# A change to a kernel

A Trainium2 kernel in raw Bass. Each change is traced through the code before it is run; then its result is given, and at the end why.

## The inputs

From the reference program:

~~~python
kernel_name = 'mk_adj_resnorm_d1_adj_512_ba9077'
_drawn_inputs = setup_inputs
def setup_inputs(seed: int = 0):
    np.random.seed(seed)
    _w = jnp.asarray
    def _rec_inputs():
        import jax
        import jax.numpy as jnp
        _gk = jax.random.key(seed)
        x = 7.22e-05 + 1 * jax.random.normal(jax.random.fold_in(_gk, 1), (128, 64, 512), jnp.float32)
        _a = jax.random.bernoulli(jax.random.fold_in(_gk, 2), 0.125, (64, 64))
        _a = jnp.logical_or(_a, jnp.swapaxes(_a, -1, -2))
        _a = jnp.logical_or(_a, jnp.eye(64, dtype=bool))
        adj = _a.astype(jnp.int32)
        return x, adj
    x, adj = _rec_inputs()
    def _L0_gnn_setup():
        import jax, jax.numpy as jnp
        import numpy as np
        LEAKY_ALPHA = 0.01
        NEG_INF = -1000000000.0
        LN_EPS = 1e-05
        def _gat_heads(x, adj, W, a):
            O = W.shape[-1]
            Wh = jnp.einsum('bnf,hfo->bhno', x, W)
            f1 = jnp.einsum('bhno,ho->bhn', Wh, a[:, :O])
            f2 = jnp.einsum('bhno,ho->bhn', Wh, a[:, O:])
            e = f1[:, :, :, None] + f2[:, :, None, :]
            e = jnp.where(e > 0, e, LEAKY_ALPHA * e)
            e = jnp.where(adj[None, None] > 0, e, NEG_INF)
            attn = jax.nn.softmax(e, axis=-1)
            return jnp.einsum('bhnm,bhmo->bhno', attn, Wh)
        key = jax.random.key(seed)
        ks = jax.random.split(key, 10)
        B, N, F_in, F_hid, H, F_out, D_ff = (8, 2048, 512, 512, 4, 512, 512)
        s = 0.05
        return {'enc_inputs': jax.random.normal(ks[0], (B, N, F_in), jnp.float32), 'adj': jax.random.randint(ks[1], (N, N), 0, 2, jnp.int32), 'W_heads': jax.random.normal(ks[2], (H, F_in, F_hid), jnp.float32) * s, 'a_heads': jax.random.normal(ks[3], (H, 2 * F_hid), jnp.float32) * s, 'W_out': jax.random.normal(ks[4], (H * F_hid, F_out), jnp.float32) * s, 'a_out': jax.random.normal(ks[5], (2 * F_out,), jnp.float32) * s, 'w1': jax.random.normal(ks[6], (F_out, D_ff), jnp.float32) * s, 'b1': jnp.zeros((D_ff,), jnp.float32), 'w2': jax.random.normal(ks[7], (D_ff, F_out), jnp.float32) * s, 'b2': jnp.zeros((F_out,), jnp.float32), 'ln_gamma': jnp.ones((F_out,), jnp.float32), 'ln_beta': jnp.zeros((F_out,), jnp.float32)}
    _L0_gnn_all = _L0_gnn_setup()
    _L0_gnn_in = {k: v for k, v in _L0_gnn_all.items() if k in ('W_heads', 'a_heads', 'W_out', 'a_out', 'w1', 'b1', 'w2', 'b2', 'ln_gamma', 'ln_beta', )}
    del _L0_gnn_all
    return {
        "x": x,
        "adj": adj,
        "L0_gnn_W_heads": _L0_gnn_in["W_heads"],
        "L0_gnn_a_heads": _L0_gnn_in["a_heads"],
        "L0_gnn_W_out": _L0_gnn_in["W_out"],
        "L0_gnn_a_out": _L0_gnn_in["a_out"],
        "L0_gnn_w1": _L0_gnn_in["w1"],
        "L0_gnn_b1": _L0_gnn_in["b1"],
        "L0_gnn_w2": _L0_gnn_in["w2"],
        "L0_gnn_b2": _L0_gnn_in["b2"],
        "L0_gnn_ln_gamma": _L0_gnn_in["ln_gamma"],
        "L0_gnn_ln_beta": _L0_gnn_in["ln_beta"],
    }
def setup_inputs(seed=0):
    import zlib
    import numpy as np
    out = dict(_drawn_inputs(seed))
    spreads = {'L0_gnn_b1': (0.0, 0.1),
     'L0_gnn_b2': (0.0, 0.1),
     'L0_gnn_ln_gamma': (1.0, 0.2),
     'L0_gnn_ln_beta': (0.0, 0.1)}
    factors = {}
    for name, (base, spread) in spreads.items():
        noise = np.random.default_rng([zlib.crc32(name.encode()), seed]).standard_normal(out[name].shape)
        drawn = base * np.exp(spread * noise) if base else spread * noise
        out[name] = jnp.asarray(drawn.astype(out[name].dtype))
    for name, factor in factors.items():
        out[name] = (out[name] * factor).astype(out[name].dtype)
    return out
~~~

## The kernel

This version passes the check below. Parts that the changes do not touch are left out, as marked.

~~~python
from contextlib import ExitStack
import numpy as np
def build(nc, x, x_t, adj, w_heads, a_heads, w_out, a_out, w1, b1, w2, b2, gamma, beta, mid, out):
    import concourse.bass as bass
    from concourse import mybir
    F32, F32R = mybir.dt.float32, mybir.dt.float32r
    ALU, ACT = mybir.AluOpType, mybir.ActivationFunctionType
    AX = mybir.AxisListType.X
    P = 128
    N = adj.shape[0]
    NH, F, O = w_heads.shape
    FT = F // P
    OT = O // P
    CB = 4
    CP = CB // 2
    T = CB * N
    CHUNKS = x.shape[0] // T
    TILES = NH * OT
    GQ = FT * CP
    LAG = 3
    RING = LAG + 1
    ALPHA = 0.01
    MASKED, OPEN = -1.0e9, 3.0e38
    DT = w1.shape[1] // P
    EPS = 1e-5
# ... lines 26 to 29 left out
    with ExitStack() as ctx:
        def sb(name, shape, dt=F32):
            return ctx.enter_context(nc.sbuf_tensor(name, shape, dt))
        def sem(name):
            return ctx.enter_context(nc.semaphore(name))
        with nc.sbuf_tensor("wh_raw", [P, NH, FT, O], F32) as wh_raw, \
                nc.sbuf_tensor("wo_raw", [P, TILES, O], F32) as wo_raw:
            pass
        with ExitStack() as feed_forward:
            def sb_ff(name, shape, dt=F32):
                return feed_forward.enter_context(nc.sbuf_tensor(name, shape, dt))
            with nc.sbuf_tensor("w1_raw", [P, FT, DT * P], F32) as w1_raw, \
                    nc.sbuf_tensor("w2_raw", [P, DT, F], F32) as w2_raw:
# ... lines 43 to 61 left out
        attn_t_hi = sb("attn_t_hi", [P, CP, NH, P], F32R)
        attn_t_lo = sb("attn_t_lo", [P, CP, NH, P], F32R)
        wo_hi = sb("wo_hi", [P, TILES, O], F32R)
        u = sb("u", [P, FT, 2 * NH])
        a_row = sb("a_row", [P, 2, O])
        x_dup = sb("x_dup", [P, F])
        attn = sb("attn", [P, CP, NH, 2, N])
        g_hi = sb("g_hi", [P, NH, FT, T], F32R)
        g_lo = sb("g_lo", [P, NH, FT, T], F32R)
        h_full = sb("h_full", [P, 2, T])
        h_hi = sb("h_hi", [P, RING, T], F32R)
        h_lo = sb("h_lo", [P, RING, T], F32R)
        logits = sb("logits", [P, CP, 2 * NH])
        logits2 = sb("logits2", [P, 2, CP])
        attn2 = sb("attn2", [P, CP, N])
        attn2_bd = sb("attn2_bd", [P, CP, P])
        attn2_t_hi = sb("attn2_t_hi", [P, CP, P], F32R)
        attn2_t_lo = sb("attn2_t_lo", [P, CP, P], F32R)
        t_hi = sb("t_hi", [P, O], F32R)
        t_lo = sb("t_lo", [P, O], F32R)
        o_buf = sb("o_buf", [P, O])
        row_max = sb("row_max", [P, CP * NH])
        row_sum = sb("row_sum", [P, CP * NH])
# ... lines 85 to 92 left out
        inv_std = sb("inv_std", [P, 2, CP])
        eps = sb("eps", [P, 1])
        ident = sb("ident", [P, P])
        same_batch = sb("same_batch", [P, P])
        node_ident = sb("node_ident", [P, N])
        with nc.sbuf_tensor("adj_i", [P, N], mybir.dt.int32) as adj_i:
            pass
        limit = sb("limit", [P, N])
        def bank(name):
            return ctx.enter_context(nc.psum_tensor(name, [P, 512], F32))
        t_ps = [[bank(f"t_ps{k}{p}") for p in range(CP)] for k in range(2)]
        h_ps = [bank(f"h_ps{k}") for k in range(2)]
        x_ps = [bank(f"x_ps{k}") for k in range(2)]
# ... lines 106 to 111 left out
        x_in, x_t_in, mid_out = sem("x_in"), sem("x_t_in"), sem("mid_out")
        const_step, const_done, limit_done = sem("const_step"), sem("const_done"), sem("limit_done")
        wh_hi_done, wh_lo_done, u_done = sem("wh_hi_done"), sem("wh_lo_done"), sem("u_done")
        wo_hi_done, wo_lo_done = sem("wo_hi_done"), sem("wo_lo_done")
        x_hi_done, x_lo_done = sem("x_hi_done"), sem("x_lo_done")
        logits_ps, logits_sb = sem("logits_ps"), sem("logits_sb")
        diag_done, spread_ps, scores_done, exps_done = (
            sem("diag_done"), sem("spread_ps"), sem("scores_done"), sem("exps_done"))
        attn_done, attn_t_ps, attn_t_hi_done, attn_t_lo_done = (
            sem("attn_done"), sem("attn_t_ps"), sem("attn_t_hi_done"), sem("attn_t_lo_done"))
        front_step = sem("front_step")
        g_ps, g_hi_done, g_lo_done = sem("g_ps"), sem("g_hi_done"), sem("g_lo_done")
# ... lines 124 to 145 left out
        stats_done, inv_done = [sem(f"stats_done{k}") for k in range(2)], [sem(f"inv_done{k}") for k in range(2)]
        scaled, aggr_turn = sem("scaled"), sem("aggr_turn")
        block = ctx.enter_context(nc.Block())
        attn_flat = attn[:, :, :, :, :].rearrange("p a h d n -> p (a h d n)")
        attn_g = attn[:, :, :, :, :].rearrange("p a h d n -> p (a h) d n")
        scores_g, attn_copy = attn_g[:, :, 0, :], attn_g[:, :, 1, :]
        HALF = TILES // 2
        a_all = wo_raw[:, HALF:HALF + 2 * NH, :]
        HEAD_TILES = NH * FT
        def after(eng, what, count):
            if not isinstance(count, int) or count > 0:
                eng.wait_ge(what, count)
        LAST = CHUNKS - 1
        LAYERS_TILES, LAYERS_PAIRS = CHUNKS * TILES, CHUNKS * CP
        first_of = lambda c: isinstance(c, int) and c == 0
        def chunks(eng, iteration):
            iteration(0, 0, first=True, last=False)
            iteration(1, 1, first=False, last=False)
            with eng.Fori(1, CHUNKS // 2 - 1, 1) as i:
                iteration(i * 2, 0, first=False, last=False)
                iteration(i * 2 + 1, 1, first=False, last=False)
            iteration(CHUNKS - 2, 0, first=False, last=False)
            iteration(CHUNKS - 1, 1, first=False, last=True)
        @block.sync
        def _(sp):
            for half in range(2):
                sp.dma_start(adj_i[half * N:(half + 1) * N, :], adj).then_inc(adj_in, 16)
            def load_wo(k):
                part = slice(k * HALF, (k + 1) * HALF)
                sp.dma_start(wo_raw[:, part, :], w_out.rearrange("(v p) o -> p v o", p=P)[:, part, :])\
                    .then_inc(wo_in[k], 16)
            def load_x(c, b):
                after(sp, x_lo_done, c * CB + b)
                for half in range(2):
                    sp.dma_start(x_dup[half * N:(half + 1) * N, :],
                                 x[bass.ts(c * CB + b, N), :]).then_inc(x_in, 16)
            def load_x_t(c, p):
                if p == 0:
                    after(sp, attn_t_ps, c * CP)
                sp.dma_start(attn_flat[:, p * F:(p + 1) * F], x_t[bass.ts(c * CP + p, P), :])\
                    .then_inc(x_t_in, 16)
            def front(c):
                for p in range(CP):
                    load_x_t(c, p)
                for b in range(CB):
                    load_x(c, b)
            def tail(c):
                for p in range(CP):
                    sp.wait_ge(o_elu, c * CP + p + 1)
                    sp.dma_start(mid[bass.ts(c * CP + p, P), :], o_buf[:, :]).then_inc(mid_out, 16)
            def iteration(c, par, first, last):
                if not last:
                    front(c + 1)
                if last:
                    sp.wait_ge(g_ps, CHUNKS * GQ)
                    load_o(0, 0)
                    load_o(1, 1)
                    sp.wait_ge(h_ps_done, LAST * TILES + 2 * OT)
                    sp.dma_start(w1_raw[:, :, :], w1.rearrange("(a p) d -> p a d", p=P)).then_inc(w_in, 16)
                    sp.dma_start(w2_raw[:, :, :], w2.rearrange("(a p) f -> p a f", p=P)).then_inc(w_in, 16)
                if not first:
                    tail(c - 1)
            def load_o(c, par):
                after(sp, ot_ps_done, (c - 1) * CP)
                after(sp, ob_done, (c - 1) * CP)
                sp.wait_ge(mid_out, (c + 1) * CP * 16)
                sp.dma_start(o_in[:, par, :, :], mid_v[:, bass.ds(c * CP, CP), :]).then_inc(o_load[par], 16)
            def load_x_again(c, par):
                after(sp, xb_done, (c - 1) * CP)
                sp.dma_start(x_again[:, par, :, :], x_v[:, bass.ds(c * CP, CP), :]).then_inc(x_load[par], 16)
            def save(c):
                for p in range(CP):
                    sp.wait_ge(res_done, c * CP + p + 1)
                    sp.dma_start(out[bass.ts(c * CP + p, P), :], res[:, p, :]).then_inc(store[p], 16)
            def ff_iteration(c, par, first, last):
                if not last and not first:
                    load_o(c + 1, 1 - par)
                    load_x_again(c + 1, 1 - par)
                if isinstance(c, int) and c == 1:
                    tail(LAST)
                if not first:
                    save(c - 1)
            for p in range(CP):
                load_x_t(0, p)
            load_x(0, 0)
            for h in range(NH):
                sp.dma_start(a_all[:, 2 * h:2 * h + 2, :].rearrange("p k o -> p (k o)"),
                             a_heads[h:h + 1, :].partition_broadcast(P)).then_inc(a_heads_in[h], 16)
                sp.dma_start(wh_raw[:, h, :, :], w_heads[h].rearrange("(a p) o -> p a o", p=P))\
                    .then_inc(wh_in[h], 16)
                if h > 0:
                    load_x(0, h)
            load_wo(0)
            sp.dma_start(a_row[:, :, :].rearrange("p a o -> p (a o)"),
                         a_out[0:1, :].partition_broadcast(P)).then_inc(a_row_in, 16)
            sp.dma_start(b1_col[:, :], b1).then_inc(row_in, 16)
            sp.wait_ge(u_done, 2 * HEAD_TILES)
            load_wo(1)
            chunks(sp, iteration)
# ... lines 245 to 253 left out
        @block.tensor
        def _(pe):
            mm, transpose = nc.tensor.matmul, nc.tensor.transpose
            def logits_of(c):
                pe.wait_ge(x_t_in, (c + 1) * CP * 16)
                after(pe, g_lo_done, c * GQ - 1)
                for p in range(CP):
                    for ft in range(FT):
                        last = mm(x_ps[0][:, p * 2 * NH:(p + 1) * 2 * NH],
                                  attn_flat[:, p * F + ft * P:p * F + (ft + 1) * P], u[:, ft, :],
                                  start=ft == 0, stop=ft == FT - 1)
                last.then_inc(logits_ps, 1)
            def spread(c):
                pe.wait_ge(diag_done, c + 1)
                mm(x_ps[0][:, :], same_batch[:, :], scores_g, start=True, stop=True).then_inc(spread_ps, 1)
            def transpose_attn(c, p):
                if p == 0:
                    pe.wait_ge(attn_done, c + 1)
                else:
                    pe.wait_ge(attn_t_lo_done, c * CP + p)
                for h in range(NH):
                    twice = attn[:, p, h, :, :].rearrange("p d n -> p (d n)")
                    last = transpose(x_ps[0][:, h * P:(h + 1) * P], twice, ident[:, :])
                last.then_inc(attn_t_ps, 1)
# ... lines 278 to 322 left out
            def spread2(c, in_loop):
                pe.wait_ge(diag2_done, c + 1)
                if in_loop:
                    pe.wait_ge(g_lo_done, (c + 2) * GQ)
                else:
                    after(pe, o_elu, c * CP)
                mm(x_ps[1][:, 0:P], same_batch[:, :], attn2[:, :, :], start=True, stop=True)\
                    .then_inc(spread2_ps, 1)
            def transpose_attn2(c):
                pe.wait_ge(attn2_done, c + 1)
                for p in range(CP):
                    last = transpose(x_ps[1][:, p * P:(p + 1) * P], attn2_bd[:, p, :], ident[:, :])
                last.then_inc(attn2_t_ps, 1)
            def attend2(c, p):
                pe.wait_ge(t_lo_done, c * CP + p + 1)
                if p == 0:
                    pe.wait_ge(attn2_t_lo_done, c + 1)
                else:
                    pe.wait_ge(o_elu, c * CP + p)
                to = x_ps[1][:, :]
                mm(to, attn2_t_hi[:, p, :], t_hi[:, :], start=True, stop=False)
                mm(to, attn2_t_hi[:, p, :], t_lo[:, :], start=False, stop=False)
                mm(to, attn2_t_lo[:, p, :], t_hi[:, :], start=False, stop=True).then_inc(o_ps, 1)
            def iteration(c, par, first, last):
# ... lines 347 to 353 left out
                for v in range(TILES):
                    if first and v % OT == 0:
                        pe.wait_ge(wh_lo_done, FT * (v // OT + 1))
                    head(c, v)
                    if v >= LAG:
# ... lines 359 to 366 left out
                        if v == 14:
                            attend2(c - 1, 1)
                    if not last:
                        if v == 1:
                            logits_of(c + 1)
                        if v == 6:
                            spread(c + 1)
# ... lines 374 to 377 left out
            def transpose_o(c, par, turn, p):
                if p == 0:
                    pe.wait_ge(o_load[par], turn * 16)
                after(pe, ot_lo_done, c * CP + p)
                for ft in range(FT):
                    last = transpose(ot_ps[:, ft * P:(ft + 1) * P], o_in[:, par, p, ft * P:(ft + 1) * P],
                                     ident[:, :])
                last.then_inc(ot_ps_done, 1)
            def hidden(c, dt):
                if dt == 0:
                    pe.wait_ge(ot_lo_done, (c + 1) * CP)
                after(pe, hid_done, c * DT + dt - 1)
                to = hid_ps[dt % 2][:, 0:T]
                for ft in range(FT):
                    a, b = (w[:, ft, dt * P:(dt + 1) * P] for w in (w1_hi, w1_lo))
                    mm(to, a, ot_hi[:, ft, :], start=ft == 0, stop=False)
                    mm(to, a, ot_lo[:, ft, :], start=False, stop=False)
                    end = mm(to, b, ot_hi[:, ft, :], start=False, stop=ft == FT - 1)
                end.then_inc(hid_ps_done, 1)
            def result(c, p):
                after(pe, y_done, (c - 1) * CP + p + 1)
                if first_of(c):
                    pe.wait_ge(t_lo_done, LAST * CP)
                for dt in range(DT):
                    if p == 0:
                        pe.wait_ge(hid_lo_done, c * DT + dt + 1)
                    a, b = (s[:, dt, p * P:(p + 1) * P] for s in (hid_hi, hid_lo))
                    to = y_ps[p][:, :]
                    mm(to, a, w2_hi[:, dt, :], start=dt == 0, stop=False)
                    mm(to, a, w2_lo[:, dt, :], start=False, stop=False)
                    end = mm(to, b, w2_hi[:, dt, :], start=False, stop=dt == DT - 1)
                end.then_inc(y_ps_done, 1)
# ... lines 410 to 422 left out
                    if not last:
                        transpose_o(c + 1, 1 - par, next_turn, p)
                    result(c, p)
            pe.wait_ge(u_done, 2 * HEAD_TILES)
            pe.wait_ge(const_done, 1)
            logits_of(0)
            spread(0)
            transpose_attn(0, 0)
            transpose_attn(0, 1)
# ... lines 432 to 446 left out
        def _(act):
            copy, exp = ACT.Copy, ACT.Exp
            def g_round(c, q):
                ft, p = q // CP, q % CP
                if q == 0:
                    after(act, h_ps_done, c * TILES)
                act.wait_ge(g_ps, c * GQ + q + 1)
                to = g_hi[:, :, ft, p * P:(p + 1) * P].rearrange("p h (b n) -> p b h n", b=2)
                act.activation(to, g_banks[q % 4][:, :].rearrange("p (b h n) -> p b h n", b=2, h=NH), copy)\
                    .then_inc(g_hi_done, 1)
            def x_round(c, b):
                act.wait_ge(x_in, (c * CB + b + 1) * 32)
                if b == 0:
                    after(act, g_ps, c * GQ)
                act.activation(x_split[:, b, :], x_dup[:, :], copy).then_inc(x_hi_done, 1)
            def exps(c):
                act.wait_ge(scores_done, c + 1)
                act.activation(scores_g, scores_g, exp).then_inc(exps_done, 1)
            def attn_t_round(c, p):
                act.wait_ge(attn_t_ps, c * CP + p + 1)
                after(act, g_ps, c * GQ)
                act.activation(attn_t_hi[:, p, :, :].rearrange("p h n -> p (h n)"), x_ps[0][:, :], copy)\
                    .then_inc(attn_t_hi_done, 1)
            def exps2(c):
                act.wait_ge(scores2_done, c + 1)
                act.activation(attn2[:, :, :], attn2[:, :, :], exp).then_inc(exps2_done, 1)
            def attn2_t_round(c):
                act.wait_ge(attn2_t_ps, c + 1)
                after(act, o_ps, c * CP)
                act.activation(attn2_t_hi[:, :, :].rearrange("p a n -> p (a n)"), x_ps[1][:, 0:CP * P], copy)\
                    .then_inc(attn2_t_hi_done, 1)
            def t_round(c, par, p):
                if p == 0:
                    act.wait_ge(t_done, (c + 1) * TILES)
                after(act, o_ps, c * CP + p)
                act.activation(t_hi[:, :], t_ps[par][p][:, :], copy).then_inc(t_hi_done, 1)
            def out_exp(c, p):
                act.wait_ge(o_ps, c * CP + p + 1)
                act.wait_ge(logits2_done, c + 1)
                after(act, mid_out, (c * CP + p) * 16)
                act.activation(o_buf[:, :], x_ps[1][:, :], exp).then_inc(o_exp, 1)
            def iteration(c, par, first, last):
                for q in range(GQ):
                    g_round(c, q)
                for v in range(TILES):
# ... lines 492 to 505 left out
                        if v == 15:
                            out_exp(c - 1, 1)
                    if not last:
                        if v in (1, 4, 7, 10):
                            x_round(c + 1, v // 3)
                        if v == 8:
                            exps(c + 1)
# ... lines 513 to 519 left out
                    after(act, t_done, c * TILES + v - LAG)
                    act.activation(h_hi[:, v % RING, :], h_full[:, v % 2, :], copy).then_inc(h_hi_done, 1)
            def weights_round(ft):
                act.wait_ge(w_in, 32)
                act.activation(w1_hi[:, ft, :], w1_raw[:, ft, :], copy).then_inc(w_hi_done, 1)
                act.activation(w2_hi[:, ft, :], w2_raw[:, ft, :], copy).then_inc(w_hi_done, 1)
            def ot_round(c, p):
                act.wait_ge(ot_ps_done, c * CP + p + 1)
                after(act, hid_ps_done, c * DT)
                act.activation(ot_hi[:, :, p * P:(p + 1) * P],
                               ot_ps[:, :].rearrange("p (f n) -> p f n", f=FT), copy).then_inc(ot_hi_done, 1)
            def deviation(c, k, ready, done):
                act.wait_ge(ready, (c + 1) * CP)
                act.activation(std[:, k, :], moments[:, k, :, 1], ACT.Sqrt, bias=eps[:, :]).then_inc(done, 1)
# ... lines 534 to 563 left out
            def wo_round(k):
                act.wait_ge(wo_in[k // HALF], 16)
                act.activation(wo_hi[:, k, :], wo_raw[:, k, :], copy).then_inc(wo_hi_done, 1)
            for h in range(NH):
                x_round(0, h)
                act.wait_ge(wh_in[h], 16)
                for ft in range(FT):
                    act.activation(wh_hi[:, h, ft, :], wh_raw[:, h, ft, :], copy).then_inc(wh_hi_done, 1)
            exps(0)
            attn_t_round(0, 0)
            attn_t_round(0, 1)
            chunks(act, iteration)
# ... lines 576 to 583 left out
        def _(dve):
            tt, ts, stt = nc.vector.tensor_tensor, nc.vector.tensor_scalar, nc.vector.scalar_tensor_tensor
            def logits_out(c):
                dve.wait_ge(logits_ps, c + 1)
                after(dve, diag_done, c)
                nc.vector.tensor_copy(logits[:, :, :].rearrange("p a k -> p (a k)"),
                                      x_ps[0][:, 0:CP * 2 * NH]).then_inc(logits_sb, 1)
            def scores(c):
                dve.wait_ge(spread_ps, c + 1)
                dve.wait_ge(logits_sb, c + 1)
                spread_view = x_ps[0][:, :].rearrange("p (a h n) -> p a h n", a=CP, h=NH)
                f1 = logits[:, :, 0:NH].unsqueeze(3).to_broadcast([P, CP, NH, N])
                sc, base = scores_g, c * 6
                tt(attn[:, :, :, 0, :], spread_view, f1, ALU.add).then_inc(front_step, 1)
                dve.wait_ge(front_step, base + 1)
                stt(sc, sc, ALPHA, sc, ALU.mult, ALU.max).then_inc(front_step, 1)
                dve.wait_ge(front_step, base + 2)
                tt(sc, sc, limit[:, :].unsqueeze(1).to_broadcast([P, CP * NH, N]), ALU.min)\
                    .then_inc(front_step, 1)
                dve.wait_ge(front_step, base + 3)
                nc.vector.tensor_reduce(row_max[:, :], sc, AX, ALU.max).then_inc(front_step, 1)
                dve.wait_ge(front_step, base + 4)
                tt(sc, sc, row_max[:, :].unsqueeze(2).to_broadcast([P, CP * NH, N]), ALU.subtract)\
                    .then_inc(scores_done, 1)
            def normalise(c):
                base = c * 6 + 4
                dve.wait_ge(exps_done, c + 1)
                nc.vector.tensor_reduce(row_sum[:, :], scores_g, AX, ALU.add).then_inc(front_step, 1)
                dve.wait_ge(front_step, base + 1)
                nc.vector.reciprocal(row_inv[:, :], row_sum[:, :]).then_inc(front_step, 1)
                dve.wait_ge(front_step, base + 2)
                inv = row_inv[:, :].unsqueeze(2).to_broadcast([P, CP * NH, N])
                tt(attn_copy, scores_g, inv, ALU.mult)
                tt(scores_g, scores_g, inv, ALU.mult).then_inc(attn_done, 1)
            def attn_t_rest(c, p):
                dve.wait_ge(attn_t_hi_done, c * CP + p + 1)
                hi, lo = (s[:, p, :, :].rearrange("p h n -> p (h n)") for s in (attn_t_hi, attn_t_lo))
                tt(lo, x_ps[0][:, :], hi.bitcast(F32), ALU.subtract).then_inc(attn_t_lo_done, 1)
            def g_rest(c, q):
                ft, p = q // CP, q % CP
                dve.wait_ge(g_hi_done, c * GQ + q + 1)
                hi, lo = (s[:, :, ft, p * P:(p + 1) * P].rearrange("p h (b n) -> p b h n", b=2)
                          for s in (g_hi, g_lo))
                tt(lo, g_banks[q % 4][:, :].rearrange("p (b h n) -> p b h n", b=2, h=NH), hi.bitcast(F32),
                   ALU.subtract).then_inc(g_lo_done, 1)
# ... lines 629 to 659 left out
            def normalise2(c):
                base = c * (2 * CP - 1 + 6) + 2 * CP - 1 + 4
                dve.wait_ge(exps2_done, c + 1)
                nc.vector.tensor_reduce(row_sum2[:, :], attn2[:, :, :], AX, ALU.add).then_inc(tail_step, 1)
                dve.wait_ge(tail_step, base + 1)
                nc.vector.reciprocal(row_inv2[:, :], row_sum2[:, :]).then_inc(tail_step, 1)
                dve.wait_ge(tail_step, base + 2)
                for half in range(2):
                    rows = slice(half * N, (half + 1) * N)
                    last = tt(attn2_bd[rows, :, half * N:(half + 1) * N], attn2[rows, :, :],
                              row_inv2[rows, :].unsqueeze(2).to_broadcast([N, CP, N]), ALU.mult)
                last.then_inc(attn2_done, 1)
            def attn2_t_rest(c):
                dve.wait_ge(attn2_t_hi_done, c + 1)
                hi, lo = (s[:, :, :].rearrange("p a n -> p (a n)") for s in (attn2_t_hi, attn2_t_lo))
                tt(lo, x_ps[1][:, 0:CP * P], hi.bitcast(F32), ALU.subtract).then_inc(attn2_t_lo_done, 1)
            def t_rest(c, par, p):
                dve.wait_ge(t_hi_done, c * CP + p + 1)
                tt(t_lo[:, :], t_ps[par][p][:, :], t_hi[:, :].bitcast(F32), ALU.subtract)\
                    .then_inc(t_lo_done, 1)
            def out_elu(c, p):
                dve.wait_ge(o_exp, c * CP + p + 1)
                ts(o_buf[:, :], o_buf[:, :], 1.0, -1.0, ALU.min, ALU.add).then_inc(o_min, 1)
                dve.wait_ge(o_min, c * CP + p + 1)
                tt(o_buf[:, :], x_ps[1][:, :], o_buf[:, :], ALU.max).then_inc(o_elu, 1)
            def iteration(c, par, first, last):
                for q in range(GQ):
                    g_rest(c, q)
                for v in range(TILES):
# ... lines 689 to 710 left out
                        if v == 15:
                            out_elu(c - 1, 1)
                    if not last:
                        if v == 2:
                            logits_out(c + 1)
                        if v == 7:
                            scores(c + 1)
# ... lines 718 to 725 left out
            def weights_rest(ft):
                for k, (raw, hi, lo) in enumerate(((w1_raw, w1_hi, w1_lo), (w2_raw, w2_hi, w2_lo))):
                    dve.wait_ge(w_hi_done, 2 * ft + k + 1)
                    tt(lo[:, ft, :], raw[:, ft, :], hi[:, ft, :].bitcast(F32), ALU.subtract).then_inc(w_lo_done, 1)
            def ot_rest(c, p):
                dve.wait_ge(ot_hi_done, c * CP + p + 1)
                hi, lo = (s[:, :, p * P:(p + 1) * P] for s in (ot_hi, ot_lo))
                tt(lo, ot_ps[:, :].rearrange("p (f n) -> p f n", f=FT), hi.bitcast(F32), ALU.subtract)\
                    .then_inc(ot_lo_done, 1)
            def moments_of(c, k, source, step, ready):
                for p in range(CP):
                    dve.wait_ge(step, c * CP + p + 1)
                    nc.vector.bn_stats(stats[:, k, p, :], source[:, p, :]).then_inc(stats_done[k], 1)
                dve.wait_ge(stats_done[k], (c + 1) * CP)
                dve.sem_inc(aggr_turn, 1)
                for p in range(CP):
                    nc.vector.bn_aggr(moments[:, k, p, :], stats[:, k, p, :]).then_inc(ready, 1)
            def inverse(c, k, done):
                dve.wait_ge(done, c + 1)
                nc.vector.reciprocal(inv_std[:, k, :], std[:, k, :]).then_inc(inv_done[k], 1)
                dve.wait_ge(inv_done[k], c + 1)
            def norms(c, rest1, rest2):
# ... lines 748 to 773 left out
                for p in range(CP):
                    after(dve, store[p], c * 16)
                    dve.wait_ge(mean2_done, c * CP + p + 1)
                    ts(res[:, p, :], z[:, p, :], moments[:, 1, p, 0:1], inv_std[:, 1, p:p + 1],
                       ALU.subtract, ALU.mult).then_inc(res_done, 1)
            def ff_iteration(c, par, first, last):
                if first:
                    scores2(LAST)
                    normalise2(LAST)
                    ot_rest(1, 0)
                    attn2_t_rest(LAST)
                    t_rest(LAST, LAST % 2, 0)
                else:
                    norms(c - 1, True, not last)
            dve.wait_ge(adj_in, 32)
            ts(limit[:, :], adj_i[:, :], 0.0, OPEN, ALU.is_gt, ALU.mult).then_inc(limit_done, 1)
            dve.wait_ge(limit_done, 1)
            ts(limit[:, :], limit[:, :], MASKED, None, ALU.add).then_inc(limit_done, 1)
            dve.wait_ge(limit_done, 2)
            nc.vector.memset(attn2_bd[:, :, :], 0.0)
            for i in range(HEAD_TILES):
                h, ft = i // FT, i % FT
                dve.wait_ge(wh_in[h], 16)
                dve.wait_ge(a_heads_in[h], 16)
                for j in range(2):
                    after(dve, u_done, 2 * i + j - 1)
                    nc.vector.tensor_tensor_reduce(
                        out=h_ps[j][:, :], in0=wh_raw[:, h, ft, :], in1=a_all[:, 2 * h + j, :], scale=1.0, scalar=0.0,
                        op0=ALU.mult, op1=ALU.add, accum_out=u[:, ft, j * NH + h:j * NH + h + 1])\
                        .then_inc(u_done, 1)
            logits_out(0)
            scores(0)
            normalise(0)
            attn_t_rest(0, 0)
            attn_t_rest(0, 1)
            nc.vector.memset(eps[:, :], EPS).then_inc(eps_done, 1)
            chunks(dve, iteration)
            for p in range(CP):
# ... lines 812 to 818 left out
        def _(pool):
            tt = nc.gpsimd.tensor_tensor
            def x_rest(c, b):
                n = c * CB + b
                pool.wait_ge(x_hi_done, n + 1)
                rest = x_split[N:P, b, :]
                tt(rest, x_dup[N:P, :], rest.bitcast(F32), ALU.subtract).then_inc(x_lo_done, 1)
                pool.wait_ge(x_lo_done, n + 1)
            def diagonal(c):
                pool.wait_ge(logits_sb, c + 1)
                pool.wait_ge(logits_ps, c + 1)
                tt(attn[:, :, :, 0, :], logits[:, :, NH:2 * NH].unsqueeze(3).to_broadcast([P, CP, NH, N]),
                   node_ident[:, :].unsqueeze(1).unsqueeze(1).to_broadcast([P, CP, NH, N]), ALU.mult)\
                    .then_inc(diag_done, 1)
            def diagonal2(c):
                pool.wait_ge(logits2_done, c + 1)
                after(pool, attn2_done, c)
                tt(attn2[:, :, :], logits2[:, 1, :].unsqueeze(2).to_broadcast([P, CP, N]),
                   node_ident[:, :].unsqueeze(1).to_broadcast([P, CP, N]), ALU.mult).then_inc(diag2_done, 1)
            def iteration(c, par, first, last):
                for v in range(TILES):
                    pool.wait_ge(h_hi_done, c * TILES + v + 1)
                    tt(h_lo[:, v % RING, :], h_full[:, v % 2, :], h_hi[:, v % RING, :].bitcast(F32),
                       ALU.subtract).then_inc(h_lo_done, 1)
                    if v == 1 and not first:
                        diagonal2(c - 1)
                    if not last:
                        if v in (2, 5, 8, 11):
                            pool.wait_ge(h_lo_done, c * TILES + v + 1)
                            x_rest(c + 1, v // 3)
                        if v == 3:
                            diagonal(c + 1)
            def sums(c, par, turn):
                for p in range(CP):
                    n = c * CP + p
                    pool.wait_ge(o_load[par], turn * 16)
                    after(pool, y_done, n - CP + 1)
                    tt(ob[:, p, :], o_in[:, par, p, :], b2_row[:, :], ALU.add).then_inc(ob_done, 1)
                    pool.wait_ge(x_load[par], turn * 16)
                    after(pool, z_done, n - CP + 1)
                    tt(xb[:, p, :], x_again[:, par, p, :], beta_row[:, :], ALU.add).then_inc(xb_done, 1)
            def ff_iteration(c, par, turn):
                for dt in range(DT):
                    pool.wait_ge(hid_hi_done, c * DT + dt + 1)
                    after(pool, y_ps_done, c * CP)
                    tt(hid_lo[:, dt, :], hid[:, dt % 2, :], hid_hi[:, dt, :].bitcast(F32), ALU.subtract)\
                        .then_inc(hid_lo_done, 1)
                    if first_of(c) and dt == 0:
                        diagonal2(LAST)
                sums(c, par, turn)
            nc.gpsimd.memset(same_batch[:, :], 0.0).then_inc(const_step, 1)
            nc.gpsimd.memset(ident[:, :], 0.0).then_inc(const_step, 1)
            pool.wait_ge(const_step, 2)
            nc.gpsimd.memset(same_batch[0:N, 0:N], 1.0).then_inc(const_step, 1)
            pool.wait_ge(const_step, 3)
            nc.gpsimd.memset(same_batch[N:P, N:P], 1.0).then_inc(const_step, 1)
            pool.wait_ge(const_step, 4)
            nc.gpsimd.affine_select(out=ident[:, :], in_=ident[:, :], compare_op=ALU.not_equal, fill=1.0,
                                    base=0, pattern=[[-1, P]], channel_multiplier=1)\
                .then_inc(const_step, 1)
            pool.wait_ge(const_step, 5)
            tt(node_ident[:, :], ident[:, 0:N], ident[:, N:P], ALU.add).then_inc(const_done, 1)
            pool.wait_ge(const_done, 1)
            for i in range(HEAD_TILES):
                h, ft = i // FT, i % FT
                if ft == 0:
                    after(pool, wh_lo_done, i)
                    x_rest(0, h)
                if i == HEAD_TILES - FT:
                    diagonal(0)
                pool.wait_ge(wh_hi_done, i + 1)
                pool.wait_ge(u_done, 2 * (i + 1))
                tt(wh_lo[:, h, ft, :], wh_raw[:, h, ft, :], wh_hi[:, h, ft, :].bitcast(F32), ALU.subtract)\
                    .then_inc(wh_lo_done, 1)
            chunks(pool, iteration)
            pool.wait_ge(t_done, LAYERS_TILES)
            pool.wait_ge(row_in, 64)
            ff_iteration(0, 0, 1)
            ff_iteration(1, 1, 1)
# ... lines 898 to 902 left out
_INS = ["x", "x_t", "adj", "w_heads", "a_heads", "w_out", "a_out", "w1", "b1", "w2", "b2", "gamma", "beta"]
def kernel(**inputs):
# ... lines 905 to 919 left out
    args = [nc.dram_tensor(f"in_{k}", arrays[f"in_{k}"].shape, mybir.dt.from_np(arrays[f"in_{k}"].dtype),
                           kind="ExternalInput").ap() for k in _INS]
    mid = nc.dram_tensor("mid", x.shape, mybir.dt.float32, kind="Internal").ap()
    out = nc.dram_tensor("out", x.shape, mybir.dt.float32, kind="ExternalOutput").ap()
# ... lines 924 to 927 left out
~~~

## The check

Each version is built for the chip and then run in the instruction-level simulator with its race detector on. The run must end, and the outputs must be finite and agree with the reference within bounds. A version can fail by a data race, a semaphore race, a deadlock, NaN or inf, wrong values, a read of memory that it has not written, or a refusal by the build. The simulator fills memory that was never written with NaN and refuses most reads of bytes that still belong to an earlier tile.

## Change 1, to the kernel above

~~~diff
--- before.py
+++ after.py
@@ -62,9 +62,11 @@
         attn_t_hi = sb("attn_t_hi", [P, CP, NH, P], F32R)
         attn_t_lo = sb("attn_t_lo", [P, CP, NH, P], F32R)
         wo_hi = sb("wo_hi", [P, TILES, O], F32R)
-        u = sb("u", [P, FT, 2 * NH])
+        u_split = sb("u_split", [P, FT, 2, 2 * NH], F32R)
         a_row = sb("a_row", [P, 2, O])
         x_dup = sb("x_dup", [P, F])
+        with nc.sbuf_tensor("diag", [P, 2, CP, NH, N], F32R) as diag:
+            pass
         attn = sb("attn", [P, CP, NH, 2, N])
         g_hi = sb("g_hi", [P, NH, FT, T], F32R)
         g_lo = sb("g_lo", [P, NH, FT, T], F32R)
@@ -74,6 +76,7 @@
         logits = sb("logits", [P, CP, 2 * NH])
         logits2 = sb("logits2", [P, 2, CP])
         attn2 = sb("attn2", [P, CP, N])
+        u = attn2[:, :, :].rearrange("p a n -> p (a n)")[:, 0:FT * 2 * NH].rearrange("p (f k) -> p f k", f=FT)
         attn2_bd = sb("attn2_bd", [P, CP, P])
         attn2_t_hi = sb("attn2_t_hi", [P, CP, P], F32R)
         attn2_t_lo = sb("attn2_t_lo", [P, CP, P], F32R)
@@ -93,7 +96,8 @@
         inv_std = sb("inv_std", [P, 2, CP])
         eps = sb("eps", [P, 1])
         ident = sb("ident", [P, P])
-        same_batch = sb("same_batch", [P, P])
+        fold = sb("fold", [4 * NH, 2 * NH])
+        same_batch = sb("same_batch", [P, P], F32R)
         node_ident = sb("node_ident", [P, N])
         with nc.sbuf_tensor("adj_i", [P, N], mybir.dt.int32) as adj_i:
             pass
@@ -112,8 +116,11 @@
         x_in, x_t_in, mid_out = sem("x_in"), sem("x_t_in"), sem("mid_out")
         const_step, const_done, limit_done = sem("const_step"), sem("const_done"), sem("limit_done")
         wh_hi_done, wh_lo_done, u_done = sem("wh_hi_done"), sem("wh_lo_done"), sem("u_done")
+        u_hi_done, u_lo_done = sem("u_hi_done"), sem("u_lo_done")
         wo_hi_done, wo_lo_done = sem("wo_hi_done"), sem("wo_lo_done")
         x_hi_done, x_lo_done = sem("x_hi_done"), sem("x_lo_done")
+        x_t_hi_done, x_t_lo_done, logits_t_ps, logits_t_sb, f2_step = (
+            sem("x_t_hi_done"), sem("x_t_lo_done"), sem("logits_t_ps"), sem("logits_t_sb"), sem("f2_step"))
         logits_ps, logits_sb = sem("logits_ps"), sem("logits_sb")
         diag_done, spread_ps, scores_done, exps_done = (
             sem("diag_done"), sem("spread_ps"), sem("scores_done"), sem("exps_done"))
@@ -146,6 +153,8 @@
         stats_done, inv_done = [sem(f"stats_done{k}") for k in range(2)], [sem(f"inv_done{k}") for k in range(2)]
         scaled, aggr_turn = sem("scaled"), sem("aggr_turn")
         block = ctx.enter_context(nc.Block())
+        f2_hi, f2_lo = (s[:, :].rearrange("p (a h) -> p a h", a=CP) for s in (row_max, row_sum))
+        folded = attn[:, :, :, :, :].rearrange("p a h d n -> p (a h d n)")[0:4 * NH, 0:T]
         attn_flat = attn[:, :, :, :, :].rearrange("p a h d n -> p (a h d n)")
         attn_g = attn[:, :, :, :, :].rearrange("p a h d n -> p (a h) d n")
         scores_g, attn_copy = attn_g[:, :, 0, :], attn_g[:, :, 1, :]
@@ -225,16 +234,15 @@
                     tail(LAST)
                 if not first:
                     save(c - 1)
-            for p in range(CP):
-                load_x_t(0, p)
-            load_x(0, 0)
             for h in range(NH):
                 sp.dma_start(a_all[:, 2 * h:2 * h + 2, :].rearrange("p k o -> p (k o)"),
                              a_heads[h:h + 1, :].partition_broadcast(P)).then_inc(a_heads_in[h], 16)
                 sp.dma_start(wh_raw[:, h, :, :], w_heads[h].rearrange("(a p) o -> p a o", p=P))\
                     .then_inc(wh_in[h], 16)
-                if h > 0:
-                    load_x(0, h)
+                if h == 0:
+                    for p in range(CP):
+                        load_x_t(0, p)
+                load_x(0, h)
             load_wo(0)
             sp.dma_start(a_row[:, :, :].rearrange("p a o -> p (a o)"),
                          a_out[0:1, :].partition_broadcast(P)).then_inc(a_row_in, 16)
@@ -254,18 +262,27 @@
         @block.tensor
         def _(pe):
             mm, transpose = nc.tensor.matmul, nc.tensor.transpose
+            def logits_t_of(c):
+                pe.wait_ge(x_t_lo_done, (c + 1) * CP)
+                after(pe, g_lo_done, c * GQ - 1)
+                for ft in range(FT):
+                    both = u_split[:, ft, :, :].rearrange("p s k -> p (s k)")
+                    mm(x_ps[0][0:4 * NH, T:2 * T], both, attn_t_hi[:, :, ft, :], start=ft == 0, stop=False)
+                    last = mm(x_ps[0][0:2 * NH, T:2 * T], u_split[:, ft, 0, :], attn_t_lo[:, :, ft, :],
+                              start=False, stop=ft == FT - 1)
+                last.then_inc(logits_t_ps, 1)
             def logits_of(c):
-                pe.wait_ge(x_t_in, (c + 1) * CP * 16)
-                after(pe, g_lo_done, c * GQ - 1)
-                for p in range(CP):
-                    for ft in range(FT):
-                        last = mm(x_ps[0][:, p * 2 * NH:(p + 1) * 2 * NH],
-                                  attn_flat[:, p * F + ft * P:p * F + (ft + 1) * P], u[:, ft, :],
-                                  start=ft == 0, stop=ft == FT - 1)
+                pe.wait_ge(logits_t_sb, c + 1)
+                for p in range(CP):
+                    last = mm(x_ps[0][:, p * 2 * NH:(p + 1) * 2 * NH], folded[:, p * P:(p + 1) * P], fold[:, :],
+                              start=True, stop=True)
                 last.then_inc(logits_ps, 1)
             def spread(c):
-                pe.wait_ge(diag_done, c + 1)
-                mm(x_ps[0][:, :], same_batch[:, :], scores_g, start=True, stop=True).then_inc(spread_ps, 1)
+                pe.wait_ge(diag_done, (c + 1) * 2)
+                for k in range(2):
+                    last = mm(x_ps[0][:, :], same_batch[:, :], diag[:, k, :, :, :].rearrange("p a h n -> p (a h n)"),
+                              start=k == 0, stop=k == 1)
+                last.then_inc(spread_ps, 1)
             def transpose_attn(c, p):
                 if p == 0:
                     pe.wait_ge(attn_done, c + 1)
@@ -326,7 +343,7 @@
                     pe.wait_ge(g_lo_done, (c + 2) * GQ)
                 else:
                     after(pe, o_elu, c * CP)
-                mm(x_ps[1][:, 0:P], same_batch[:, :], attn2[:, :, :], start=True, stop=True)\
+                mm(x_ps[1][:, 0:P], same_batch[:, :].bitcast(F32), attn2[:, :, :], start=True, stop=True)\
                     .then_inc(spread2_ps, 1)
             def transpose_attn2(c):
                 pe.wait_ge(attn2_done, c + 1)
@@ -367,7 +384,9 @@
                         if v == 14:
                             attend2(c - 1, 1)
                     if not last:
-                        if v == 1:
+                        if v == 3:
+                            logits_t_of(c + 1)
+                        if v == 4:
                             logits_of(c + 1)
                         if v == 6:
                             spread(c + 1)
@@ -423,8 +442,9 @@
                     if not last:
                         transpose_o(c + 1, 1 - par, next_turn, p)
                     result(c, p)
-            pe.wait_ge(u_done, 2 * HEAD_TILES)
+            pe.wait_ge(u_lo_done, 1)
             pe.wait_ge(const_done, 1)
+            logits_t_of(0)
             logits_of(0)
             spread(0)
             transpose_attn(0, 0)
@@ -459,6 +479,15 @@
                 if b == 0:
                     after(act, g_ps, c * GQ)
                 act.activation(x_split[:, b, :], x_dup[:, :], copy).then_inc(x_hi_done, 1)
+            def x_t_round(c):
+                after(act, g_ps, c * GQ)
+                for p in range(CP):
+                    act.wait_ge(x_t_in, (c * CP + p + 1) * 16)
+                    act.activation(attn_t_hi[:, p, :, :].rearrange("p h n -> p (h n)"),
+                                   attn_flat[:, p * F:(p + 1) * F], copy).then_inc(x_t_hi_done, 1)
+            def logits_t_out(c):
+                act.wait_ge(logits_t_ps, c + 1)
+                act.activation(folded, x_ps[0][0:4 * NH, T:2 * T], copy).then_inc(logits_t_sb, 1)
             def exps(c):
                 act.wait_ge(scores_done, c + 1)
                 act.activation(scores_g, scores_g, exp).then_inc(exps_done, 1)
@@ -506,6 +535,10 @@
                         if v == 15:
                             out_exp(c - 1, 1)
                     if not last:
+                        if v == 0:
+                            x_t_round(c + 1)
+                        if v == 3:
+                            logits_t_out(c + 1)
                         if v in (1, 4, 7, 10):
                             x_round(c + 1, v // 3)
                         if v == 8:
@@ -565,10 +598,13 @@
                 act.wait_ge(wo_in[k // HALF], 16)
                 act.activation(wo_hi[:, k, :], wo_raw[:, k, :], copy).then_inc(wo_hi_done, 1)
             for h in range(NH):
-                x_round(0, h)
                 act.wait_ge(wh_in[h], 16)
                 for ft in range(FT):
                     act.activation(wh_hi[:, h, ft, :], wh_raw[:, h, ft, :], copy).then_inc(wh_hi_done, 1)
+                if h == 0:
+                    x_t_round(0)
+                x_round(0, h)
+            logits_t_out(0)
             exps(0)
             attn_t_round(0, 0)
             attn_t_round(0, 1)
@@ -585,9 +621,14 @@
             tt, ts, stt = nc.vector.tensor_tensor, nc.vector.tensor_scalar, nc.vector.scalar_tensor_tensor
             def logits_out(c):
                 dve.wait_ge(logits_ps, c + 1)
-                after(dve, diag_done, c)
+                after(dve, diag_done, c * 2)
                 nc.vector.tensor_copy(logits[:, :, :].rearrange("p a k -> p (a k)"),
-                                      x_ps[0][:, 0:CP * 2 * NH]).then_inc(logits_sb, 1)
+                                      x_ps[0][:, 0:CP * 2 * NH]).then_inc(f2_step, 1)
+                f2 = logits[:, :, NH:2 * NH]
+                dve.wait_ge(f2_step, c * 2 + 1)
+                nc.vector.tensor_copy(f2_hi.bitcast(F32R), f2).then_inc(f2_step, 1)
+                dve.wait_ge(f2_step, c * 2 + 2)
+                tt(f2_lo, f2, f2_hi, ALU.subtract).then_inc(logits_sb, 1)
             def scores(c):
                 dve.wait_ge(spread_ps, c + 1)
                 dve.wait_ge(logits_sb, c + 1)
@@ -711,7 +752,7 @@
                         if v == 15:
                             out_elu(c - 1, 1)
                     if not last:
-                        if v == 2:
+                        if v == 4:
                             logits_out(c + 1)
                         if v == 7:
                             scores(c + 1)
@@ -801,6 +842,10 @@
                         out=h_ps[j][:, :], in0=wh_raw[:, h, ft, :], in1=a_all[:, 2 * h + j, :], scale=1.0, scalar=0.0,
                         op0=ALU.mult, op1=ALU.add, accum_out=u[:, ft, j * NH + h:j * NH + h + 1])\
                         .then_inc(u_done, 1)
+            dve.wait_ge(u_done, 2 * HEAD_TILES)
+            nc.vector.tensor_copy(u_split[:, :, 0, :], u).then_inc(u_hi_done, 1)
+            dve.wait_ge(u_hi_done, 1)
+            tt(u_split[:, :, 1, :], u, u_split[:, :, 0, :].bitcast(F32), ALU.subtract).then_inc(u_lo_done, 1)
             logits_out(0)
             scores(0)
             normalise(0)
@@ -826,10 +871,14 @@
                 pool.wait_ge(x_lo_done, n + 1)
             def diagonal(c):
                 pool.wait_ge(logits_sb, c + 1)
-                pool.wait_ge(logits_ps, c + 1)
-                tt(attn[:, :, :, 0, :], logits[:, :, NH:2 * NH].unsqueeze(3).to_broadcast([P, CP, NH, N]),
-                   node_ident[:, :].unsqueeze(1).unsqueeze(1).to_broadcast([P, CP, NH, N]), ALU.mult)\
-                    .then_inc(diag_done, 1)
+                for k, part in enumerate((f2_hi, f2_lo)):
+                    tt(diag[:, k, :, :, :], part.unsqueeze(3).to_broadcast([P, CP, NH, N]),
+                       node_ident[:, :].unsqueeze(1).unsqueeze(1).to_broadcast([P, CP, NH, N]), ALU.mult)\
+                        .then_inc(diag_done, 1)
+            def x_t_rest(c, p):
+                pool.wait_ge(x_t_hi_done, c * CP + p + 1)
+                hi, lo = (s[:, p, :, :].rearrange("p h n -> p (h n)") for s in (attn_t_hi, attn_t_lo))
+                tt(lo, attn_flat[:, p * F:(p + 1) * F], hi.bitcast(F32), ALU.subtract).then_inc(x_t_lo_done, 1)
             def diagonal2(c):
                 pool.wait_ge(logits2_done, c + 1)
                 after(pool, attn2_done, c)
@@ -846,7 +895,9 @@
                         if v in (2, 5, 8, 11):
                             pool.wait_ge(h_lo_done, c * TILES + v + 1)
                             x_rest(c + 1, v // 3)
-                        if v == 3:
+                        if v < CP:
+                            x_t_rest(c + 1, v)
+                        if v == 4:
                             diagonal(c + 1)
             def sums(c, par, turn):
                 for p in range(CP):
@@ -877,19 +928,26 @@
                                     base=0, pattern=[[-1, P]], channel_multiplier=1)\
                 .then_inc(const_step, 1)
             pool.wait_ge(const_step, 5)
-            tt(node_ident[:, :], ident[:, 0:N], ident[:, N:P], ALU.add).then_inc(const_done, 1)
+            tt(node_ident[:, :], ident[:, 0:N], ident[:, N:P], ALU.add).then_inc(const_step, 1)
+            pool.wait_ge(const_step, 6)
+            tt(fold[:, :], ident[0:4 * NH, 0:2 * NH], ident[0:4 * NH, 2 * NH:4 * NH], ALU.add)\
+                .then_inc(const_done, 1)
             pool.wait_ge(const_done, 1)
             for i in range(HEAD_TILES):
                 h, ft = i // FT, i % FT
-                if ft == 0:
-                    after(pool, wh_lo_done, i)
-                    x_rest(0, h)
-                if i == HEAD_TILES - FT:
-                    diagonal(0)
                 pool.wait_ge(wh_hi_done, i + 1)
                 pool.wait_ge(u_done, 2 * (i + 1))
                 tt(wh_lo[:, h, ft, :], wh_raw[:, h, ft, :], wh_hi[:, h, ft, :].bitcast(F32), ALU.subtract)\
                     .then_inc(wh_lo_done, 1)
+                if i == FT - 1:
+                    for p in range(CP):
+                        x_t_rest(0, p)
+                    pool.wait_ge(x_t_lo_done, CP)
+                if ft == FT - 1:
+                    pool.wait_ge(wh_lo_done, i + 1)
+                    x_rest(0, h)
+                if i == HEAD_TILES - FT - 1:
+                    diagonal(0)
             chunks(pool, iteration)
             pool.wait_ge(t_done, LAYERS_TILES)
             pool.wait_ge(row_in, 64)
~~~

### Trace

1. Hunks in order, constants P=128, N=64, NH=FT=4, CP=2, T=256, CHUNKS=32, GQ=8.
 - `u` becomes a view of `attn2`; `u_split` [128,4,2,8] F32R is new; `diag` [128,2,2,4,64] F32R is opened and closed just before `attn`.
 - `fold` [16,8] is new; `same_batch` becomes F32R.
 - Semaphores `u_hi_done`, `u_lo_done`, `x_t_hi_done`, `x_t_lo_done`, `logits_t_ps`, `logits_t_sb`, `f2_step` are new.
 - `f2_hi`/`f2_lo` are views of `row_max`/`row_sum`; `folded` is `attn` partitions 0:16, 256 columns.
 - SP: start-up loads reordered; `load_x_t(0, p)` follows the first weight load.
 - PE: `logits_t_of` into `x_ps[0][0:16, 256:512]`, `logits_of` through `fold`, `spread` in two matmuls; trips moved to v=3 and v=4.
 - ACT: `x_t_round`, `logits_t_out`; new start-up order.
 - DVE: `logits_out` splits f2; `u_split` is made; trip moved to v=4.
 - Pool: `diagonal` twice, `x_t_rest`, `fold`, new start-up order.

2. Space. `diag` is 1024×4 = 4096 B, the same as `attn`, and shares its place. `u` goes (128 B), while `u_split` adds 256 B and `fold` 32 B: net 160 B. The total cannot be formed; the growth is small.

3. `u` in `attn2`: 32 of 128 columns. The writer is the `accum_out` of the reduce, 32 increments of `u_done`. The reader waits `u_done` at 32, then `u_hi_done` at 1. The next writer is `diagonal2(0)`, behind `logits2_done`, which DVE reaches later. Closed.

4. The algebra. Row s*8+k of the 16 output rows holds part s of u. Rows 0:8 gather hi·hi and hi·lo, and rows 8:16 lo·hi. `fold` is `ident[0:16,0:8]+ident[0:16,8:16]`, which adds row k and row 8+k. `attn_t_hi[:, :, ft, :]` has 2×128 = 256 columns, matching `x_ps[0][0:4 * NH, T:2 * T]`. The `start=True` at ft=0 covers all 16 partitions; the narrower matmul adds to columns already written. Rows 8:16 receive no stop flag, but the Trainium skill's PSUM page says `last_mm` has no observable effect on hardware. Values hold.

5. Does `diag` overwrite something live? It covers x_t, `folded` and the scores. Pool waits `logits_sb`, which follows `logits_ps`, which follows the reads of `folded`, which followed `x_t_lo_done`. `scores` writes `attn` only after `spread_ps`. Both `diag_done` counts are doubled: PE waits (c+1)*2 and DVE c*2. Closed.

6. `row_max` and `row_sum` as f2 parts: Pool reads them, then `scores` rewrites `row_max` after `spread_ps`, which follows `diag_done`. `f2_step` goes 1,2 at c=0, 3,4 at c=1 and 63,64 at c=31, matching c*2+1 and c*2+2. Closed.

7. Start-up deadlock? Pool reaches `diagonal(0)` at i=11, needing `logits_sb` 1. That needs `u_lo_done`, thus `wh_in[3]`. SP issues this after `load_x(0, 2)`, which needs `x_lo_done` 2, given by Pool at i=7. ACT must pass `x_round(0, 3)` before `logits_t_out(0)`; its load needs `x_lo_done` 3, given at i=11 before `diagonal(0)`. The chain moves.

8. Loop deadlock? ACT at v=0 rounds x_t, Pool at v=0 and v=1 writes the rest, PE at v=3 runs `logits_t_of`, ACT at v=3 copies, and PE and DVE at v=4 go on. Pool's `diagonal` follows at v=4 and `spread` at v=6. The printed order is consistent; the tile lines of `head` and `iteration` are left out, so nothing is said about them.

9. `attn_t_hi` reuse: `after(act, g_ps, c * GQ)` with c+1 waits for all gathers of the old chunk, so the attention there has been consumed. `attn_t_round` later waits `attn_t_ps`, issued by PE after the logits matmuls, and ACT itself has already waited for `logits_t_ps`. Closed.

10. The x_t waits. The old reader used `pe.wait_ge(x_t_in, (c + 1) * CP * 16)`: 32 at c=0, the full sum of both loads. The new one is `act.wait_ge(x_t_in, (c * CP + p + 1) * 16)`, so 16 for p=0. Are the two loads ever in flight together?

11. SP runs `for p in range(CP): load_x_t(0, p)`. At c=0 `after` has count 0 and waits for nothing; in later chunks only p=0 waits, for `attn_t_ps`. The p=1 load follows with no wait on p=0, and both say `.then_inc(x_t_in, 16)` on one semaphore.

12. Can 16 mean anything but "p=0 landed"? The Trainium skill's DMA page says each of up to 16 engines posts its own +1, that completion is not FIFO per issuing engine, and that two DMAs in flight on one semaphore can satisfy a wait before the first has landed. For example, 10 increments from p=0 and 6 from p=1 make 16. ACT would then read `attn_flat[:, 0:512]` with parts still missing. Nothing earlier on ACT closes this: before `x_t_round(0)` it waits only on `wh_in[0]`, another semaphore.

13. Does it recur? At c=1 the p=0 wait is 48, with 32 complete from chunk 0 and two loads again in flight. At c=31 it is 63*16 = 1008, with the same split. The p=1 wait, (c+1)*32, is complete, but it comes after the first read. Pool's read stands behind `x_t_hi_done` and inherits the defect for p=0.

14. Comparison with other shared counts. `x_in` is waited for at 32, both halves, and the next load stands behind `x_lo_done`. `w_in` is waited for at 32. `wh_in[h]`, `a_heads_in[h]` and `store[p]` are separate semaphores. Only the new p=0 wait takes a partial sum of two concurrent DMAs.

15. Operand legality: Pool's new instructions touch SBUF only; ACT and DVE read PSUM as fp32; the `spread2` cast keeps both operands F32. No printed line shows a refusal.

16. Weighing: deadlock, aliasing and arithmetic close. The p=0 wait on `x_t_in` can be met by increments of either load, from the first chunk on and on every run. The forecast is a semaphore race at that wait; the data race on `attn_flat` is its consequence.

Verdict before the run: it fails with a semaphore race (chance of passing: 7 in 100).

### Result

The version was refused by the build.

~~~text
AssertionError: memset: ap has dtype dt.float32r, which MEMSET cannot write (the compiler back end fails NEFF generation with NCC_IXCG864, an ISA check); memset a float32 bitcast of the access pattern instead, ap.bitcast(dt.float32), which fills it with the constant's float32 bits (a float32r matmul truncates the low 12 mantissa bits of whatever the tile holds)
  line 982, in kernel: build(nc, *args, mid, out)
  line 863, in build: @block.gpsimd
  line 920, in _: nc.gpsimd.memset(same_batch[:, :], 0.0).then_inc(const_step, 1)
~~~

## Trying a fix

The build refuses `nc.gpsimd.memset(same_batch[:, :], 0.0)` at line 920 because its operand is `dt.float32r`, which MEMSET cannot write. The change set this off by declaring `same_batch` as `F32R` for the split `spread`, while its fills stayed as they were. The fills of `same_batch[0:N, 0:N]` and `same_batch[N:P, N:P]` have the same slip. All three need an F32 view; 0.0 and 1.0 have zero low mantissa bits, so the F32R matmul loses nothing. Changing the declaration back would undo the F32R `spread`. The refusal came before any run and so hid what steps 10 to 13 traced: the p=0 wait on `x_t_in` takes 16 from two unordered loads. Waiting for the full `(c + 1) * CP * 16` before either read mends that too.

~~~diff
--- before.py
+++ after.py
@@ -482,6 +482,6 @@
             def x_t_round(c):
                 after(act, g_ps, c * GQ)
-                for p in range(CP):
-                    act.wait_ge(x_t_in, (c * CP + p + 1) * 16)
+                act.wait_ge(x_t_in, (c + 1) * CP * 16)
+                for p in range(CP):
                     act.activation(attn_t_hi[:, p, :, :].rearrange("p h n -> p (h n)"),
                                    attn_flat[:, p * F:(p + 1) * F], copy).then_inc(x_t_hi_done, 1)
@@ -918,10 +918,10 @@
                         diagonal2(LAST)
                 sums(c, par, turn)
-            nc.gpsimd.memset(same_batch[:, :], 0.0).then_inc(const_step, 1)
+            nc.gpsimd.memset(same_batch[:, :].bitcast(F32), 0.0).then_inc(const_step, 1)
             nc.gpsimd.memset(ident[:, :], 0.0).then_inc(const_step, 1)
             pool.wait_ge(const_step, 2)
-            nc.gpsimd.memset(same_batch[0:N, 0:N], 1.0).then_inc(const_step, 1)
+            nc.gpsimd.memset(same_batch[0:N, 0:N].bitcast(F32), 1.0).then_inc(const_step, 1)
             pool.wait_ge(const_step, 3)
-            nc.gpsimd.memset(same_batch[N:P, N:P], 1.0).then_inc(const_step, 1)
+            nc.gpsimd.memset(same_batch[N:P, N:P].bitcast(F32), 1.0).then_inc(const_step, 1)
             pool.wait_ge(const_step, 4)
             nc.gpsimd.affine_select(out=ident[:, :], in_=ident[:, :], compare_op=ALU.not_equal, fill=1.0,
~~~

All three fills now name F32 bytes, and no other printed memset has an F32R operand. The new wait is 32 at c=0 and 2048 at c=31; both loads are issued back to back, so it adds no circular wait, and the next chunk's loads stand behind `attn_t_ps`. No space is added. The remaining risks are the rows 8:16, which the narrower accumulating matmul does not write, and the left-out lines. A pass is more likely than not. Chance of passing: 72 in 100.

The patched version passed the check.

The run confirms that with float32 views the build accepts the fills and the check passes; the patched version was not run on a chip. The patch cures the refusal. No run tested the `x_t_in` hunk alone. It gives up rounding p=0 while p=1 still lands; one semaphore per load would keep that. "2048 at c=31" is false: 32*2*16 = 1024.

## Why change 1 failed

The rule that decides the case comes from the build's message: a memset may not write a float32r access pattern, whatever constant it writes. Before the change the same three fills stood on a tensor of the default F32, and that dtype protected them.

On a chip. The build refuses this version, so no program exists and nothing reaches a chip.

The trace in hindsight. Step 15 went wrong. It closed with "No printed line shows a refusal", after looking at engines, memories and the `spread2` cast. Step 1 had noted "`same_batch` becomes F32R", but no step then visited the unchanged instructions that write it. It was assumed that a writer which served an F32 tensor also serves an F32R one.

Steps 10 to 13 named a second fault: 16 on `x_t_in` while two loads share the semaphore. The Trainium skill's DMA page supports the arithmetic, but the build stopped before any simulation, so no run showed that fault. The forecast of a semaphore race in step 16, and the verdict's reason with it, therefore named the wrong failure: the refusal comes first.

To carry over. When a change retypes an existing tensor to float32r, list every instruction that writes it, the unchanged initialisers included, and check that each may write that dtype; a memset may not.
